# A change to a kernel

A Trainium2 kernel in Tile. Each change is traced through the code before it is run; then its result is given, and at the end why.

## The kernel

This version passes the check below.

~~~python
from contextlib import ExitStack
import concourse.bass as bass
import concourse.tile as tile
from concourse import mybir
from concourse.masks import make_identity
from concourse._compat import with_exitstack
F32 = mybir.dt.float32
AF = mybir.ActivationFunctionType
OP = mybir.AluOpType
AX = mybir.AxisListType
PSUM = bass.MemoryType.PSUM
P = 128
LN_EPS = 1e-5
GAT_NEG = -9000000000000000.0
FLOW_NEG = -1e16
BIG = 3.0e38
@with_exitstack
def gnn_stack_kernel(
    ctx: ExitStack,
    tc: tile.TileContext,
    x: bass.AP,
    adj: bass.AP,
    w_self: bass.AP,
    w_nbr: bass.AP,
    bias0: bass.AP,
    net_params: bass.AP,
    w_gat: bass.AP,
    a_gat: bass.AP,
    w_heads: bass.AP,
    b_heads: bass.AP,
    w_out: bass.AP,
    b_out: bass.AP,
    out: bass.AP,
):
    nc = tc.nc
    B, N, F = x.shape
    C = N // P
    H, _, D = w_heads.shape
    G = min(8, B)
    NG = B // G
    F2 = 2 * F
    const = ctx.enter_context(tc.tile_pool(name="const", bufs=1))
    xpool = ctx.enter_context(tc.tile_pool(name="xpool", bufs=1))
    tiny = ctx.enter_context(tc.tile_pool(name="tiny", bufs=4))
    ident = const.tile([P, P], F32, name="ident")
    make_identity(nc, ident)
    adj_p = const.tile([P, C, C, P], F32, name="adj_p")
    setup_ctx = ExitStack()
    setup = setup_ctx.enter_context(tc.tile_pool(name="setup", bufs=1))
    adj_raw = setup.tile([P, C, N], F32, name="adj_raw")
    nc.sync.dma_start(adj_raw, adj.rearrange("(p c) m -> p c m", c=C))
    xs = []
    for g in range(NG):
        xg = xpool.tile([P, G, C, F], F32, name=f"x{g}")
        step = 2 if g == 0 else G
        for k in range(0, G, step):
            nc.scalar.dma_start(
                xg[:, k : k + step],
                x[g * G + k : g * G + k + step].rearrange("b (p c) f -> p b c f", c=C),
            )
        xs.append(xg)
    def load_blockdiag(src, name, pool=setup):
        t = pool.tile([P, F2], F32, name=name)
        nc.vector.memset(t, 0.0)
        for k in range(2):
            nc.gpsimd.dma_start(t[k * F : (k + 1) * F, k * F : (k + 1) * F], src)
        return t
    ws2 = load_blockdiag(w_self, "ws2")
    wn2 = load_blockdiag(w_nbr, "wn2")
    net = net_params.rearrange("(l f g) -> l f g", f=F, g=F)
    wl2 = [load_blockdiag(net[i], f"wl2_{i}") for i in range(net.shape[0])]
    wg2 = load_blockdiag(w_gat, "wg2", const)
    def load_row(src, name):
        t = setup.tile([P, F], F32, name=name)
        nc.gpsimd.dma_start(
            t, bass.AP(tensor=src.tensor, offset=src.offset, ap=[[0, P], [1, F]])
        )
        return t
    bias0_b = load_row(bias0, "bias0_b")
    a12 = const.tile([P, 2], F32, name="a12")
    b_out2 = const.tile([P, 1], F32, name="b_out2")
    wh_sb = const.tile([P, H, D], F32, name="wh_sb")
    for k in range(2):
        rows = slice(k * F, (k + 1) * F)
        nc.gpsimd.dma_start(a12[rows, :], a_gat.rearrange("(o f) -> f o", f=F))
        nc.gpsimd.dma_start(b_out2[rows, :], b_out.rearrange("(f o) -> f o", o=1))
        nc.gpsimd.dma_start(wh_sb[rows], w_heads.rearrange("h f d -> f h d"))
    wo_sb = const.tile([P, H, F], F32, name="wo_sb")
    nc.gpsimd.dma_start(wo_sb, w_out.rearrange("(h d) f -> d h f", d=D))
    bh_raw = setup.tile([H, D], F32, name="bh_raw")
    nc.gpsimd.dma_start(bh_raw, b_heads)
    eps = const.tile([P, 1], F32, name="eps")
    nc.vector.memset(eps, LN_EPS)
    for c in range(C):
        nc.vector.tensor_copy(adj_p[:, c], adj_raw[:, c].rearrange("p (q k) -> p k q", k=C))
    wgT2 = const.tile([P, F2], F32, name="wgT2")
    bh = const.tile([P, H], F32, name="bh")
    adj_t_ctx = ExitStack()
    adj_t_pool = adj_t_ctx.enter_context(tc.tile_pool(name="adjt", bufs=1))
    adj_t = adj_t_pool.tile([P, C, N], F32, name="adj_t")
    with tc.tile_pool(name="ps_setup", bufs=2, space=PSUM) as ps:
        for k in range(C):
            pt = ps.tile([P, N], F32, name="pt")
            for c in range(C):
                nc.tensor.transpose(pt[:, c * P : (c + 1) * P], adj_p[:, c, k, :], ident)
            nc.vector.tensor_copy(adj_t[:, k, :], pt)
        pw = ps.tile([P, N], F32, name="pt")
        nc.tensor.transpose(pw[:, :P], wg2, ident)
        nc.vector.tensor_copy(wgT2, pw[:, :P])
        pb = ps.tile([P, N], F32, name="pt")
        nc.tensor.transpose(pb[:, :H], bh_raw, ident[:H, :H])
        nc.vector.tensor_copy(bh, pb[:, :H])
    def stats(sq_tile, width, g):
        xg = xs[g]
        nb = G * C
        x3 = xg.rearrange("p b c f -> p (b c) f")
        mean = tiny.tile([P, nb], F32, name="mean", bufs=NG + 1)
        nc.vector.tensor_reduce(mean, x3, AX.X, OP.add)
        nc.vector.tensor_scalar(mean, mean, 1.0 / F, None, op0=OP.mult)
        var = tiny.tile([P, nb], F32, name="var")
        for part in range(0, nb, width):
            cols = slice(part, part + width)
            sq = sq_tile([P, width, F])
            nc.vector.tensor_tensor(
                sq, x3[:, cols], mean[:, cols, None].to_broadcast([P, width, F]), OP.subtract
            )
            nc.gpsimd.tensor_tensor(sq, sq, sq, OP.mult)
            nc.vector.tensor_reduce(var[:, cols], sq, AX.X, OP.add)
        std = tiny.tile([P, nb], F32, name="std")
        nc.scalar.activation(std, var, AF.Sqrt, bias=eps, scale=1.0 / F)
        rstd = tiny.tile([P, nb], F32, name="rstd", bufs=NG + 1)
        nc.vector.reciprocal(rstd, std)
        return mean, rstd
    def norm(pool, g, j, st):
        mean, rstd = (t[:, :, :, None].to_broadcast([P, 2, C, F]) for t in st)
        h = pool.tile([P, C, 2, F], F32, name="hn")
        hv = h.rearrange("p c k f -> p k c f")
        nc.vector.tensor_tensor(hv, xs[g][:, 2 * j : 2 * j + 2], mean, OP.subtract)
        for k in range(2):
            nc.vector.scalar_tensor_tensor(
                hv[:, k], hv[:, k], 0.0, rstd[:, k], op0=OP.max, op1=OP.mult
            )
        return h
    def pair_transpose(ps_pool, sb_tile, h, tag, evac, ps_tag="ps"):
        pt = ps_pool.tile([P, N], F32, name=f"{tag}_ps", tag=ps_tag)
        for c in range(C):
            nc.tensor.transpose(pt[:, c * P : (c + 1) * P], h[:, c], ident)
        t = sb_tile(tag)
        evac(t, pt)
        return t
    gat_stats = [None] * (B // 2)
    with (
        tc.tile_pool(name="ln_a", bufs=3) as lnp,
        tc.tile_pool(name="h_a", bufs=6) as hap,
        tc.tile_pool(name="work_a", bufs=3) as wk,
        tc.tile_pool(name="ps_a", bufs=4, space=PSUM) as ps_t,
        tc.tile_pool(name="ps_o", bufs=4, space=PSUM) as ps_o,
    ):
        def pair_of(i):
            b = 2 * i
            return xs[b // G][:, b % G : b % G + 2]
        class Norm:
            def __init__(self, i):
                self.i = i
            def a(self):
                x4 = pair_of(self.i)
                self.mean = tiny.tile([P, 2, C], F32, name="mean2", bufs=B // 2 + 6)
                nc.vector.tensor_reduce(self.mean, x4, AX.X, OP.add)
                nc.vector.tensor_scalar(self.mean, self.mean, 1.0 / F, None, op0=OP.mult)
                self.h = hap.tile([P, C, 2, F], F32, name="hn")
                self.hv = self.h.rearrange("p c k f -> p k c f")
                nc.vector.tensor_tensor(
                    self.hv, x4, self.mean[:, :, :, None].to_broadcast([P, 2, C, F]),
                    OP.subtract,
                )
                self.sq = lnp.tile([P, 2, C, F], F32, name="sq")
                nc.scalar.activation(self.sq, self.hv, AF.Square)
            def b(self):
                var = tiny.tile([P, 2, C], F32, name="var2")
                nc.vector.tensor_reduce(var, self.sq, AX.X, OP.add)
                self.std = tiny.tile([P, 2, C], F32, name="std2")
                nc.scalar.activation(self.std, var, AF.Sqrt, bias=eps, scale=1.0 / F)
            def c(self):
                self.rstd = tiny.tile([P, 2, C], F32, name="rstd2", bufs=B // 2 + 6)
                nc.vector.reciprocal(self.rstd, self.std)
            def relu(self):
                for k in range(2):
                    nc.vector.scalar_tensor_tensor(
                        self.hv[:, k], self.hv[:, k], 0.0,
                        self.rstd[:, k, :, None].to_broadcast([P, C, F]),
                        op0=OP.max, op1=OP.mult,
                    )
        def neighbours(lhs, tag):
            p = ps_t.tile([P, N], F32, name=f"{tag}_ps", tag="ps")
            for k in range(C):
                nc.tensor.matmul(
                    p, lhsT=lhs(k), rhs=adj_t[:, k, :], start=(k == 0), stop=(k == C - 1)
                )
            t = wk.tile([P, N], F32, name=tag)
            nc.scalar.copy(t, p)
            return t
        def project(terms, tag):
            p = ps_o.tile([P, C, 2, F], F32, name=tag, tag="po")
            for c in range(C):
                for i, (t, w) in enumerate(terms):
                    nc.tensor.matmul(
                        p[:, c],
                        lhsT=t[:, c * P : (c + 1) * P],
                        rhs=w,
                        start=(i == 0),
                        stop=(i == len(terms) - 1),
                    )
            return p
        M = B // 2
        n0, n1, n2, nt1b = {}, {}, {}, {}
        def ends(i):
            po = project([(nt1b.pop(i), wl2[1])], "po1b")
            x4 = pair_of(i)
            for k in range(2):
                nc.vector.scalar_tensor_tensor(
                    x4[:, k], po[:, :, k, :], 0.0, x4[:, k], op0=OP.max, op1=OP.add
                )
        def norms(some):
            some = [n for n in some if n is not None]
            for n in some:
                n.a()
            for n in some:
                n.b()
            for n in some:
                n.c()
            for n in some:
                if n.relu_too:
                    n.relu()
        def make(store, i, relu_too=True):
            if 0 <= i < M:
                store[i] = Norm(i)
                store[i].relu_too = relu_too
                return store[i]
        norms([make(n0, 0)])
        norms([make(n0, 1)])
        for k in range(M + 4):
            l0, l1 = k < M, 0 <= k - 2 < M
            if l1:
                h = n1.pop(k - 2).h
                nt1 = neighbours(lambda c: h[:, c], "nt1")
            if 0 <= k - 3 < M:
                ends(k - 3)
            if l0:
                n = n0.pop(k)
                nc.gpsimd.tensor_tensor(
                    pair_of(k).rearrange("p k c f -> p (k c) f"),
                    pair_of(k).rearrange("p k c f -> p (k c) f"),
                    bias0_b[:, None, :].to_broadcast([P, 2 * C, F]),
                    OP.add,
                )
                ht = pair_transpose(
                    ps_t, lambda n: wk.tile([P, N], F32, name=n), n.h, "ht0", nc.scalar.copy
                )
                nt0 = neighbours(lambda c: n.h[:, c], "nt0")
            if l1:
                po = project([(nt1, wl2[0])], "po1a")
                z = wk.tile([P, C, F2], F32, name="z")
                nc.scalar.activation(z, po.rearrange("p c b f -> p c (b f)"), AF.Relu)
            if l0:
                po = project([(ht, ws2), (nt0, wn2)], "po0")
            if l1:
                nt1b[k - 2] = neighbours(lambda c: z[:, c, :], "nt1b")
            norms([make(n2, k - 4, False), make(n1, k - 1), make(n0, k + 2)])
            if l0:
                x4 = pair_of(k)
                nc.vector.tensor_tensor(x4, x4, po.rearrange("p c k f -> p k c f"), OP.add)
            if 0 <= k - 4 < M:
                n = n2.pop(k - 4)
                gat_stats[k - 4] = (n.mean, n.rstd)
    adj_t_ctx.close()
    setup_ctx.close()
    pbuf = ctx.enter_context(tc.tile_pool(name="pbuf", bufs=2))
    def row_pair(name):
        return wk.tile([P, 2, N], F32, name=name, tag="row", bufs=H + 3)
    wk = ctx.enter_context(tc.tile_pool(name="work_b", bufs=2))
    dram = ctx.enter_context(
        tc.tile_pool(name="dram", bufs=3, space=bass.MemoryType.DRAM)
    )
    ps_s = ctx.enter_context(tc.tile_pool(name="ps_s", bufs=2, space=PSUM))
    ps_m = ctx.enter_context(tc.tile_pool(name="ps_m", bufs=3, space=PSUM))
    ps_v = ctx.enter_context(tc.tile_pool(name="ps_v", bufs=1, space=PSUM))
    adj_f = adj_p.rearrange("p c k q -> p c (k q)")
    neg = const.tile([P, C, N], F32, name="neg")
    nc.vector.tensor_scalar(neg, adj_f, 0.0, GAT_NEG, op0=OP.is_le, op1=OP.mult)
    flow_neg = const.tile([P, C, N], F32, name="flow_neg")
    nc.vector.tensor_scalar(flow_neg, adj_f, 0.0, FLOW_NEG, op0=OP.is_equal, op1=OP.mult)
    least = const.tile([P, B * C + 1], F32, name="least")
    least_out = const.tile([P, B // 2], F32, name="least_out")
    recs = [const.tile([P, 32], F32, name=f"rec{i}") for i in range(2)]
    for rec in recs:
        nc.gpsimd.memset(rec, 0.0)
    m2 = const.tile([P, H, F], F32, name="m2")
    wa = const.tile([P, 2], F32, name="wa")
    wa1 = const.tile([P, 2], F32, name="wa1")
    wa2 = const.tile([P, P], F32, name="wa2")
    whT = wk.tile([P, H, 2, F], F32, name="whT", tag="s_att", bufs=3)
    pt = ps_m.tile([P, H, F], F32, name="whT_ps", tag="m")
    for h in range(H):
        nc.tensor.transpose(pt[:, h], wh_sb[:F, h, :], ident[:F, :F])
    for k in range(2):
        nc.vector.tensor_copy(whT[:, :, k], pt)
    pm = ps_m.tile([P, H, F], F32, name="m2_ps", tag="m")
    for h in range(H):
        nc.tensor.matmul(
            pm[:, h],
            lhsT=whT[:, h].rearrange("p k f -> p (k f)"),
            rhs=whT[:, h, 0],
            start=True,
            stop=True,
        )
    nc.vector.tensor_copy(m2, pm)
    nc.vector.tensor_reduce(
        least[:, B * C :], m2.rearrange("p h f -> p (h f)"), AX.X, OP.min,
        apply_absolute_value=True,
    )
    pa = ps_m.tile([P, 2], F32, name="wa_ps", tag="m")
    nc.tensor.matmul(pa, lhsT=wg2, rhs=a12, start=True, stop=True)
    nc.vector.tensor_copy(wa, pa)
    nc.vector.memset(wa1, 0.0)
    for k in range(2):
        rows = slice(k * F, (k + 1) * F)
        nc.vector.tensor_copy(wa1[rows, k : k + 1], wa[rows, 0:1])
    nc.vector.memset(wa2, 1.0)
    nc.vector.tensor_scalar(wa2, wa2, wa[:, 1:2], None, op0=OP.mult)
    def leaky(t):
        nc.vector.scalar_tensor_tensor(t, t, 0.01, t, op0=OP.mult, op1=OP.max)
    def halves(k):
        return slice(k * F, (k + 1) * F)
    class Pair:
        general = False
        def begin(self):
            self.p = pbuf.tile([P, 2, C, N], F32, name="p_att")
            self.sum = tiny.tile([P, 2, C], F32, name="sum_att")
            self.negmax = tiny.tile([P, 2, C], F32, name="negmax")
        def prep_pe(self, step):
            pass
        def prep_late(self, step):
            pass
        def leads(self, off):
            return False
        def row_halves(self, off):
            pass
        def end_pe(self, step):
            pass
        def end_late(self, step):
            pass
        def scores(self, r):
            pass
        def finish_rows(self, r, s, t, ns):
            def exp(k):
                nc.scalar.activation(
                    self.p[:, k, r, :], ns[k], AF.Exp,
                    bias=self.negmax[:, k, r : r + 1], scale=-1.0,
                    accum_out=self.sum[:, k, r : r + 1],
                )
            for k in range(2):
                nc.vector.tensor_tensor_reduce(
                    out=ns[k], in0=s[k], in1=t[k], scale=-1.0, scalar=BIG,
                    op0=OP.add, op1=OP.min, accum_out=self.negmax[:, k, r : r + 1],
                )
                if k == 0:
                    exp(0)
            return lambda: exp(1)
        def transpose(self, j):
            pt = pbuf.tile([P, 2, N], F32, name="pt_att", bufs=3)
            self.pts = getattr(self, "pts", []) + [pt]
            ps = [ps_m.tile([P, 2, C, F], F32, name="pt_ps", tag="m") for half in range(2)]
            for k in range(2):
                for r in range(C):
                    for half in range(2):
                        nc.tensor.transpose(
                            ps[half][:, k, r],
                            self.p[halves(half), k, r, j * P : (j + 1) * P],
                            ident[halves(half), halves(half)],
                        )
            pth = pt.rearrange("p k (r half q) -> p k r half q", r=C, half=2)
            for half in range(2):
                nc.scalar.copy(pth[:, :, :, half, :], ps[half])
        def values(self, j):
            pt = self.pts.pop(0)
            if j == 0:
                self.av = ps_v.tile([P, N], F32, name="av")
            for k in range(2):
                nc.tensor.matmul(
                    self.av[halves(k), :], lhsT=self.v(k, j), rhs=pt[:, k, :],
                    start=(j == 0), stop=(j == C - 1),
                )
        def recips(self):
            rec = recs[0]
            recs.append(recs.pop(0))
            nc.vector.reciprocal(rec[:, : 2 * C], self.sum.rearrange("p k r -> p (k r)"))
            rect = tiny.tile([P, 32], F32, name="rect")
            nc.vector.transpose(rect, rec)
            row = dram.tile([2 * C, P], F32, name="rec_row")
            for q in range(P // 32):
                nc.sync.dma_start(
                    row[:, q * 32 : (q + 1) * 32], rect[q * 32 : q * 32 + 2 * C, :]
                )
            self.recb = wk.tile([P, N], F32, name="recb")
            for k in range(2):
                nc.sync.dma_start(
                    self.recb[halves(k), :],
                    row[k * C : (k + 1) * C]
                    .rearrange("(o r) p -> o (r p)", o=1)
                    .to_broadcast([F, N]),
                )
        def normalize(self):
            self.o = wk.tile([P, N], F32, name="o_att")
            nc.vector.tensor_tensor(self.o, self.av, self.recb, OP.mult)
        def back_pe(self, t):
            self.back_ps = ps_m.tile([P, C, 2, F], F32, name="back_ps", tag="m")
            for c in range(C):
                nc.tensor.transpose(
                    self.back_ps[:, c], t[:, c * P : (c + 1) * P], ident
                )
        def back_late(self, b, to=None):
            xb = xs[b // G][:, b % G : b % G + 2]
            to = xb if to is None else to
            nc.vector.tensor_tensor(
                to, xb, self.back_ps.rearrange("p c k f -> p k c f"), OP.add
            )
            return to
    class Gat(Pair):
        def __init__(self, b):
            self.b = b
        def prep_late(self, step):
            b = self.b
            if step == -1:
                self.h = norm(wk, b // G, (b % G) // 2, gat_stats[b // 2])
            elif step == 1:
                self.e1 = tiny.tile([P, C, 2], F32, name="e1")
                nc.vector.tensor_scalar(self.e1, self.e1_ps, -0.8, None, op0=OP.mult)
            elif step == 2:
                for k in range(2):
                    nc.vector.tensor_scalar(self.e2s[k], self.e2[k], 0.2, None, op0=OP.mult)
        def prep_pe(self, step):
            if step == 0:
                self.ht_wh = row_pair("ht_wh")
                self.ht = pair_transpose(
                    ps_m, lambda n: self.ht_wh[:, 0], self.h, "ht2", nc.scalar.copy, "m"
                )
            elif step == 1:
                pv = ps_m.tile([P, C, F2], F32, name="wh_ps", tag="m")
                for c in range(C):
                    nc.tensor.matmul(
                        pv[:, c], lhsT=self.ht[:, c * P : (c + 1) * P], rhs=wgT2,
                        start=True, stop=True,
                    )
                self.wh = self.ht_wh[:, 1].rearrange("p (c g) -> p c g", c=C)
                nc.scalar.copy(self.wh, pv)
                self.e1_ps = ps_m.tile([P, C, 2], F32, name="e1_ps", tag="m")
                for c in range(C):
                    nc.tensor.matmul(
                        self.e1_ps[:, c], lhsT=self.ht[:, c * P : (c + 1) * P], rhs=wa1,
                        start=True, stop=True,
                    )
            elif step == 2:
                e2, e2s = row_pair("e2"), row_pair("e2s")
                self.e2 = [e2[:, k] for k in range(2)]
                self.e2s = [e2s[:, k] for k in range(2)]
                for k in range(2):
                    ps = ps_m.tile([P, N], F32, name="e2_ps", tag="m")
                    nc.tensor.matmul(
                        ps, lhsT=wa2[halves(k), :], rhs=self.ht[halves(k), :],
                        start=True, stop=True,
                    )
                    nc.scalar.copy(self.e2[k], ps)
        def soft(self, r, mid):
            if r == 0:
                self.begin()
            l = wk.tile([P, 2, N], F32, name="l_att", tag="s_att", bufs=3)
            for k in range(2):
                nc.vector.scalar_tensor_tensor(
                    l[:, k], self.e2s[k], self.e1[:, r, k : k + 1], self.e2[k],
                    op0=OP.add, op1=OP.max,
                )
                if k == 0:
                    mid()
            l = [l[:, k] for k in range(2)]
            return self.finish_rows(r, l, [neg[:, r]] * 2, l)
        def v(self, k, j):
            return self.wh[:, j, halves(k)]
        def end_pe(self, step):
            if step == 1:
                nc.scalar.activation(self.lo, self.lo, AF.Exp)
            elif step == 2:
                self.back_pe(self.lo)
            elif step == 4 and self.b % G == G - 2:
                mean, var = Gat.sums
                self.std = tiny.tile([P, G, C], F32, name="std3")
                nc.scalar.activation(self.std, var, AF.Sqrt, bias=eps, scale=1.0 / F)
        def end_late(self, step):
            b = self.b
            if step == 0:
                self.lo_sq = row_pair("lo_sq")
                self.lo = self.lo_sq[:, 0]
                nc.vector.tensor_scalar(self.lo, self.o, 0.0, None, op0=OP.min)
            elif step == 1:
                nc.vector.scalar_tensor_tensor(
                    self.lo, self.lo, -1.0, self.o, op0=OP.add, op1=OP.max
                )
            elif step == 2:
                xb = self.back_late(b)
                if b % G == 0:
                    Gat.sums = [
                        tiny.tile([P, G, C], F32, name=n, bufs=NG + 1)
                        for n in ("mean3", "var3")
                    ]
                mean = Gat.sums[0][:, b % G : b % G + 2]
                nc.vector.tensor_reduce(mean, xb, AX.X, OP.add)
                nc.vector.tensor_scalar(mean, mean, 1.0 / F, None, op0=OP.mult)
                self.sq = self.lo_sq[:, 1].rearrange("p (k c f) -> p k c f", k=2, c=C)
                nc.vector.tensor_tensor(
                    self.sq, xb, mean[:, :, :, None].to_broadcast([P, 2, C, F]), OP.subtract
                )
                nc.gpsimd.tensor_tensor(self.sq, self.sq, self.sq, OP.mult)
            elif step == 3:
                nc.vector.tensor_reduce(
                    Gat.sums[1][:, b % G : b % G + 2], self.sq, AX.X, OP.add
                )
            elif step == 4 and b % G == G - 2:
                rstd = tiny.tile([P, G, C], F32, name="rstd3", bufs=NG + 1)
                nc.vector.reciprocal(rstd, self.std)
                flow_stats.append(
                    [t.rearrange("p b c -> p (b c)") for t in (Gat.sums[0], rstd)]
                )
    def flow_rows(u, r, mid):
        ps = u.s_ps.pop(r)
        s = wk.tile([P, 2, N], F32, name="s_att", bufs=3)
        nc.vector.tensor_tensor(
            s, ps, adj_f[:, r, None, :].to_broadcast([P, 2, N]), OP.mult
        )
        mid()
        s = [s[:, k] for k in range(2)]
        if Pair.general:
            t = row_pair("t_att")
            t = [t[:, k] for k in range(2)]
            for k in range(2):
                nc.vector.tensor_scalar(
                    t[k], s[k], 0.0, FLOW_NEG, op0=OP.is_equal, op1=OP.mult
                )
        else:
            t = [flow_neg[:, r]] * 2
        return u.finish_rows(r, s, t, s)
    def flow_scores(u, r, g, x):
        ps = ps_s.tile([P, 2, N], F32, name="s_ps")
        u.s_ps[r] = ps
        for k in range(2):
            nc.tensor.matmul(
                ps[:, k], lhsT=g[halves(k), r * P : (r + 1) * P], rhs=x[halves(k), :],
                start=True, stop=True,
            )
    class Heads(Pair):
        hn = {}
        hx = {}
        cat = {}
        def __init__(self, b, i):
            self.b, self.i = b, i
            self.s_ps = {}
        def prep_late(self, step):
            b = self.b
            if step == -2 and self.i == 0:
                mean, rstd = flow_stats[b // G]
                cols = slice((b % G) * C, (b % G + 1) * C)
                h = wk.tile([P, C, 2, F], F32, name="hn3", bufs=3)
                nc.vector.tensor_tensor(
                    h[:, :, 0, :], xs[b // G][:, b % G],
                    mean[:, cols, None].to_broadcast([P, C, F]), OP.subtract,
                )
                nc.vector.scalar_tensor_tensor(
                    h[:, :, 0, :], h[:, :, 0, :], 0.0,
                    rstd[:, cols, None].to_broadcast([P, C, F]), op0=OP.max, op1=OP.mult,
                )
                nc.gpsimd.tensor_copy(h[:, :, 1, :], h[:, :, 0, :])
                nc.vector.tensor_reduce(
                    least[:, b * C : (b + 1) * C], h[:, :, 0, :], AX.X, OP.max
                )
                Heads.hn[b] = h
        def prep_pe(self, step):
            b, i = self.b, self.i
            if step == -1 and i == 0:
                Heads.hx[b] = pair_transpose(
                    ps_m, lambda n: wk.tile([P, N], F32, name=n), Heads.hn[b], "hx",
                    nc.scalar.copy, "m",
                )
        def leads(self, off):
            return off == END + 1 or off == -C and self.i % 2 == 0
        def row_halves(self, off):
            b, i = self.b, self.i
            if off == -C:
                pss = [ps_m.tile([P, N], F32, name="g_ps", tag="m") for k in range(2)]
                for k in range(2):
                    u = self.pair[k]
                    u.x = Heads.hx[b]
                    u.hnv = Heads.hn[b]
                    nc.tensor.matmul(
                        pss[k],
                        lhsT=m2[halves(k), 2 * u.i : 2 * u.i + 2, :].rearrange(
                            "p h f -> p (h f)"
                        ),
                        rhs=u.x[halves(k), :],
                        start=True,
                        stop=True,
                    )
                for k in range(2):
                    u = self.pair[k]
                    u.g = wk.tile([P, N], F32, name="g", bufs=4)
                    nc.scalar.copy(u.g, pss[k])
            else:
                pss = []
                for k in range(2):
                    h = 2 * i + k
                    ps = ps_m.tile([P, N], F32, name="y_ps", tag="m")
                    nc.tensor.matmul(
                        ps, lhsT=wh_sb[halves(k), h, :], rhs=self.o[halves(k), :],
                        start=True, stop=True,
                    )
                    pss.append(ps)
                self.cat = row_pair("cat")
                for k in range(2):
                    h = 2 * i + k
                    nc.scalar.activation(
                        self.cat[:, k], pss[k], AF.Identity, bias=bh[:, h : h + 1], scale=1.0
                    )
                    Heads.cat[b, h] = self.cat[:, k]
        def scores(self, r):
            flow_scores(self, r, self.g, self.x)
        def soft(self, r, mid):
            if r == 0:
                self.begin()
            return flow_rows(self, r, mid)
        def v(self, k, j):
            return self.hnv[:, j, k, :]
        def end_late(self, step):
            if step == 2:
                leaky(self.cat)
    class Out(Pair):
        def __init__(self, b):
            self.b = b
            self.s_ps = {}
        def prep_pe(self, step):
            b = self.b
            h = step + 2 * C - 2
            if h == 0:
                self.gps = ps_m.tile([P, N], F32, name="gT_ps", tag="m")
            if 0 <= h < H:
                for k in range(2):
                    nc.tensor.matmul(
                        self.gps[halves(k), :], lhsT=wo_sb[:, h, :],
                        rhs=Heads.cat[b + k, h], start=(h == 0), stop=(h == H - 1),
                    )
            if h == H - 1:
                self.gT = wk.tile([P, N], F32, name="gT", bufs=1)
                nc.scalar.copy(self.gT, self.gps)
            elif h == H:
                ps = ps_m.tile([P, C, P], F32, name="gV_ps", tag="m")
                for c in range(C):
                    nc.tensor.transpose(ps[:, c], self.gT[:, c * P : (c + 1) * P], ident)
                self.gV = wk.tile([P, C, P], F32, name="gV", bufs=1)
                nc.scalar.copy(self.gV, ps)
        def prep_late(self, step):
            if step == 2 and not Pair.general:
                nc.vector.tensor_reduce(
                    least_out[:, self.b // 2 : self.b // 2 + 1], self.gT, AX.X, OP.min,
                    apply_absolute_value=True,
                )
            elif step == 3 and self.b == B - 2 and not Pair.general:
                Out.again = any_zero()
        def scores(self, r):
            flow_scores(self, r, self.gT, self.gT)
        def soft(self, r, mid):
            if r == 0:
                self.begin()
            return flow_rows(self, r, mid)
        def v(self, k, j):
            return self.gV[:, j, halves(k)]
        def end_pe(self, step):
            if step == 1:
                nc.scalar.activation(self.o, self.o, AF.Identity, bias=b_out2, scale=1.0)
            elif step == 2:
                self.back_pe(self.o)
        def end_late(self, step):
            if step == 1:
                leaky(self.o)
            elif step == 2:
                xb = row_pair("y")[:, 0].rearrange("p (k c f) -> p k c f", k=2, c=C)
                self.back_late(self.b, xb)
                for k in range(2):
                    nc.sync.dma_start(
                        out[self.b + k].rearrange("(p c) f -> p c f", c=C), xb[:, k]
                    )
    TR = C + 1
    VA = TR + 1
    END = VA + C - 1
    def run(units):
        units = units + [None] * 4
        def at(k, off, span=C):
            for u in range(len(units)):
                if units[u] and 0 <= k - u * C - off < span:
                    yield units[u], k - u * C - off
        exps = []
        def led_in(k):
            for u, j in at(k, -3 * C, 3 * C + END + 5):
                if u.leads(j - 3 * C):
                    yield u, j - 3 * C
        def slot(k):
            for u, r in at(k, -1):
                u.scores(r)
            led = list(led_in(k))
            for u, off in led:
                u.row_halves(off)
            while exps:
                exps.pop(0)()
            def transposes():
                for u, j in at(k, TR):
                    u.transpose(j)
            if not led:
                transposes()
            for u, j in at(k, VA):
                u.values(j)
            for u, j in at(k, -3 * C, 3 * C):
                u.prep_pe(j - 2 * C)
            if led:
                transposes()
            for u, j in at(k, END, 5):
                u.end_pe(j)
            def mid():
                for u, j in at(k, END, 1):
                    u.normalize()
            now = list(at(k, 0))
            for u, r in now:
                exps.append(u.soft(r, mid))
            if not list(led_in(k + 1)):
                while exps:
                    exps.pop(0)()
            if not now:
                mid()
            for u, j in at(k, END, 5):
                u.end_late(j)
            for u, j in at(k, TR, 1):
                u.recips()
            for u, j in at(k, -3 * C, 3 * C):
                u.prep_late(j - 2 * C)
        with tc.manual_schedule(
            engines={
                mybir.EngineType.PE,
                mybir.EngineType.DVE,
                mybir.EngineType.Activation,
            }
        ):
            for k in range(-3 * C, len(units) * C):
                slot(k)
    def any_zero():
        def across(src, rows, name):
            ps = ps_m.tile([P, P], F32, name=name, tag="m")
            n = src.shape[0]
            nc.tensor.transpose(ps[:rows, :n], src, ident[:n, :n])
            return ps[:rows, :n]
        own = tiny.tile([P, 1], F32, name="own")
        nc.vector.tensor_reduce(own, least, AX.X, OP.min)
        two = tiny.tile([1, 2], F32, name="two")
        nc.vector.tensor_reduce(two[:, 0:1], across(own, 1, "own_ps"), AX.X, OP.min)
        best = tiny.tile([B // 2, 2], F32, name="best")
        nc.vector.tensor_reduce(
            best,
            across(least_out, B // 2, "out_ps").rearrange("b (k f) -> b k f", k=2),
            AX.X, OP.max,
        )
        worst = tiny.tile([B // 2, 1], F32, name="worst")
        nc.vector.tensor_reduce(worst, best, AX.X, OP.min)
        nc.vector.tensor_reduce(
            two[:, 1:2], across(worst, 1, "worst_ps"), AX.X, OP.min
        )
        flag = tiny.tile([1, 1], F32, name="flag")
        nc.vector.tensor_reduce(flag, two, AX.X, OP.min)
        again = tiny.tile([1, 1], mybir.dt.int32, name="again")
        nc.vector.tensor_scalar(again, flag, 0.0, None, op0=OP.is_equal)
        return again
    flow_stats = []
    flow = []
    due = []
    for b in range(B):
        heads = [Heads(b, i) for i in range(H // 2)]
        for i, u in enumerate(heads):
            u.pair = heads[i // 2 * 2 : i // 2 * 2 + 2]
            flow.append(u)
            if due and due[0][0] == (b, i):
                flow.append(Out(due.pop(0)[1]))
        if b % 2 == 1:
            due.append(((b + 1, 2), b - 1))
    flow += [None, None, None, Out(B - 2)]
    run([Gat(b) for b in range(0, B, 2)] + flow)
    again = nc.values_load(Out.again[0:1, 0:1])
    Pair.general = True
    with tc.If(again):
        run(flow)
_INS = [
    "x", "adj",
    "L0_gnn_weight_self", "L0_gnn_weight_neighbor", "L0_gnn_bias",
    "L1_gnn_net_params",
    "L2_gnn_W", "L2_gnn_a",
    "L3_gnn_Wh", "L3_gnn_bh", "L3_gnn_W_out", "L3_gnn_b_out",
]
def kernel(**inputs):
    import numpy as _np
    import concourse.bacc as _bacc
    import concourse.tile as _tile
    from concourse import mybir as _mybir
    from concourse.bass_utils import run_bass_kernel_spmd as _run
    nc = _bacc.Bacc("TRN2", target_bir_lowering=False, num_devices=1)
    arrays, args = {}, []
    for name in _INS:
        a = _np.ascontiguousarray(inputs[name])
        arrays[f"in_{name}_dram"] = a
        args.append(
            nc.dram_tensor(
                f"in_{name}_dram", a.shape, _mybir.dt.from_np(a.dtype), kind="ExternalInput"
            ).ap()
        )
    shape = tuple(inputs["x"].shape)
    args.append(nc.dram_tensor("out_0_dram", shape, _mybir.dt.float32, kind="ExternalOutput").ap())
    with _tile.TileContext(nc) as tc:
        gnn_stack_kernel(tc, *args)
    r = _run(nc, [arrays], core_ids=[0])
    return r.results[0]["out_0_dram"]
~~~

## The check

Each version is built for the chip and then run in the instruction-level simulator with its race detector on. The run must end, and the outputs must be finite and agree with the reference within bounds. A version can fail by a data race, a semaphore race, a deadlock, NaN or inf, wrong values, a read of memory that it has not written, or a refusal by the build. The simulator fills memory that was never written with NaN and refuses most reads of bytes that still belong to an earlier tile. Tile gives a tile its slot at its first write; tiles of one tag take their slots in the order in which the code first writes them, while other ready work may be reordered; a deadlock over slots is found when the kernel is built. The race detector takes semaphore waits and drains, with what follows from them, as order. Queue order serves between TensorE's matmuls and transposes, except in the row-tile case below; on another engine it does not order a compute instruction's write after an earlier compute instruction's read, whatever the distance. It also counts as data races, when nothing orders them, two engines on one PSUM bank and 32-partition quadrant, reads included; two matmuls from different row tiles of one tiling mode into one bank and quadrant; and two Pool instructions in which different Q7 cores both read or both write the same 16 partitions, the cores being counted from each operand's start partition. A wait on an engine's compute instruction covers its earlier compute instructions. Most reads of SBUF or PSUM bytes last written under another tensor's name are refused, padding included.

## Change 1, to the kernel above

~~~diff
--- before.py
+++ after.py
@@ -133,7 +133,7 @@
         return mean, rstd
     def norm(pool, g, j, st):
         mean, rstd = (t[:, :, :, None].to_broadcast([P, 2, C, F]) for t in st)
-        h = pool.tile([P, C, 2, F], F32, name="hn")
+        h = pool.tile([P, C, 2, F], F32, name="hn", bufs=3)
         hv = h.rearrange("p c k f -> p k c f")
         nc.vector.tensor_tensor(hv, xs[g][:, 2 * j : 2 * j + 2], mean, OP.subtract)
         for k in range(2):
@@ -567,7 +567,7 @@
             if step == -2 and self.i == 0:
                 mean, rstd = flow_stats[b // G]
                 cols = slice((b % G) * C, (b % G + 1) * C)
-                h = wk.tile([P, C, 2, F], F32, name="hn3", bufs=3)
+                h = wk.tile([P, C, 2, F], F32, name="hn3", tag="hn", bufs=3)
                 nc.vector.tensor_tensor(
                     h[:, :, 0, :], xs[b // G][:, b % G],
                     mean[:, cols, None].to_broadcast([P, C, F]), OP.subtract,
@@ -609,7 +609,7 @@
                     )
                 for k in range(2):
                     u = self.pair[k]
-                    u.g = wk.tile([P, N], F32, name="g", bufs=4)
+                    u.g = wk.tile([P, N], F32, name="g", bufs=3)
                     nc.scalar.copy(u.g, pss[k])
             else:
                 pss = []
@@ -643,9 +643,9 @@
         def __init__(self, b):
             self.b = b
             self.s_ps = {}
-        def prep_pe(self, step):
+        def product(self, off):
             b = self.b
-            h = step + 2 * C - 2
+            h = off + 2 * C + 2
             if h == 0:
                 self.gps = ps_m.tile([P, N], F32, name="gT_ps", tag="m")
             if 0 <= h < H:
@@ -655,9 +655,10 @@
                         rhs=Heads.cat[b + k, h], start=(h == 0), stop=(h == H - 1),
                     )
             if h == H - 1:
-                self.gT = wk.tile([P, N], F32, name="gT", bufs=1)
+                self.gT = wk.tile([P, N], F32, name="gT", bufs=LATE + 1)
                 nc.scalar.copy(self.gT, self.gps)
-            elif h == H:
+        def prep_pe(self, step):
+            if step == 2:
                 ps = ps_m.tile([P, C, P], F32, name="gV_ps", tag="m")
                 for c in range(C):
                     nc.tensor.transpose(ps[:, c], self.gT[:, c * P : (c + 1) * P], ident)
@@ -669,8 +670,6 @@
                     least_out[:, self.b // 2 : self.b // 2 + 1], self.gT, AX.X, OP.min,
                     apply_absolute_value=True,
                 )
-            elif step == 3 and self.b == B - 2 and not Pair.general:
-                Out.again = any_zero()
         def scores(self, r):
             flow_scores(self, r, self.gT, self.gT)
         def soft(self, r, mid):
@@ -685,7 +684,9 @@
             elif step == 2:
                 self.back_pe(self.o)
         def end_late(self, step):
-            if step == 1:
+            if step == 0 and self.b == B - 2 and not Pair.general:
+                Out.again = any_zero()
+            elif step == 1:
                 leaky(self.o)
             elif step == 2:
                 xb = row_pair("y")[:, 0].rearrange("p (k c f) -> p k c f", k=2, c=C)
@@ -694,10 +695,11 @@
                     nc.sync.dma_start(
                         out[self.b + k].rearrange("(p c) f -> p c f", c=C), xb[:, k]
                     )
+    LATE = 3
     TR = C + 1
     VA = TR + 1
     END = VA + C - 1
-    def run(units):
+    def run(units, products):
         units = units + [None] * 4
         def at(k, off, span=C):
             for u in range(len(units)):
@@ -723,6 +725,8 @@
                 transposes()
             for u, j in at(k, VA):
                 u.values(j)
+            for n, u in products:
+                u.product(k - n * C)
             for u, j in at(k, -3 * C, 3 * C):
                 u.prep_pe(j - 2 * C)
             if led:
@@ -784,21 +788,32 @@
     flow_stats = []
     flow = []
     due = []
+    products = []
+    late = []
     for b in range(B):
         heads = [Heads(b, i) for i in range(H // 2)]
         for i, u in enumerate(heads):
             u.pair = heads[i // 2 * 2 : i // 2 * 2 + 2]
             flow.append(u)
             if due and due[0][0] == (b, i):
-                flow.append(Out(due.pop(0)[1]))
+                out_unit = Out(due.pop(0)[1])
+                products.append((len(flow), out_unit))
+                if out_unit.b < B - 2 - 2 * LATE:
+                    flow.append(out_unit)
+                else:
+                    late.append(out_unit)
         if b % 2 == 1:
             due.append(((b + 1, 2), b - 1))
-    flow += [None, None, None, Out(B - 2)]
-    run([Gat(b) for b in range(0, B, 2)] + flow)
+    last = Out(B - 2)
+    flow += late
+    products.append((len(flow), last))
+    flow.append(last)
+    gat = [Gat(b) for b in range(0, B, 2)]
+    run(gat + flow, [(len(gat) + n, u) for n, u in products])
     again = nc.values_load(Out.again[0:1, 0:1])
     Pair.general = True
     with tc.If(again):
-        run(flow)
+        run(flow, products)
 _INS = [
     "x", "adj",
     "L0_gnn_weight_self", "L0_gnn_weight_neighbor", "L0_gnn_bias",
~~~

### Trace

1. The diff in order.
 - `norm`: tag "hn" in `wk` gets `bufs=3`.
 - `Heads.prep_late`: "hn3" moves under tag "hn", 3 slots.
 - `row_halves`: tag "g" goes from 4 slots to 3.
 - `Out`: the head products leave `prep_pe` for `product(off)`, with `h = off + 2 * C + 2`. "gT" gets `LATE + 1` = 4 slots. `prep_pe` keeps the transposes into "gV_ps" and the copy into "gV", now at `step == 2`.
 - `any_zero()` moves from `prep_late` step 3 to `end_late` step 0 of the last `Out`.
 - `run(units, products)`: a product loop on PE and ACT, between `values` and `prep_pe`.
 - Flow: three `Out` units are held back and placed, adjacent, before the last one, where three `None` stood.

2. Constants. "gT" fills 128 partitions from two halves of `F`, so F = 64. `[P, N]` in one PSUM bank and `ps_m` tiles of `[P, 2, C, F]` fit N = 512, C = 4. The old code made `gV` at `h == H` within steps up to 3, and the new one makes it at step 2, where the old h is 2 + 8 - 2 = 8, so H = 8. TR = 5, VA = 6, END = 9. With `off` = k - 4u, a `prep` step equals off + 4.

3. Does the product formula keep its time? Old h = step + 6 = off + 10. New h = off + 8 + 2 = off + 10. For heads of the second graph at units s to s+3, n = s + 7 and product h runs in slot 4s + 18 + h. `cat` of heads 2i and 2i+1 is written at off 10 and made leaky at off 11, slot 4(s+i) + 11. The tightest is h = 6: leaky in slot 4s + 23, read in slot 4s + 24. For the last `Out`, the three held-back units fill the places of the `None` entries, so n is again s + 7. Every read follows its write in code order.

4. Does "hn" have room with Gat and Heads sharing 3 slots? A Gat `h` is written at off -5 and transposed at off -4, so it is short lived. A Heads `h` lives from slot 4u - 6 to the last `values` of head unit 3, about 4u + 21, or 4u + 25 with an `Out` between. The next graph's comes at 4u + 10 or 4u + 14, and the one after no sooner than 4u + 26. Two Heads tiles and one short Gat tile fit. The shapes are equal, so no stale bytes enter through padding.

5. Does "g" with 3 slots block? A pair writes two tiles in slot 4u - 4. The first is read by `scores` in slots 4u - 1 to 4u + 2, the second through 4u + 6. The next pair writes in slot 4u + 4: one slot is held by neither tile of this pair, and the first tile's last read is in slot 4u + 2, earlier in PE's code order. At that moment one old and two new tiles live, exactly 3. With an `Out` between the units, the second is read through 4u + 10 and the next pair writes in slot 4u + 8; again 3. This fits.

6. Does "gT" hold? The held-back units are those with b >= B - 8, that is B-8, B-6 and B-4, and the last is B-2. Their four gT tiles are all live until late, and 4 slots hold them. The tile before these, of B-10, is read by its own `scores` long before. Space: two "hn" tiles of 2 KiB and one "g" of 2 KiB go away, while three more "gT" of 2 KiB come, a net of zero per partition.

7. Does "gV" hold, now that `Out` units are adjacent? Its line stands between the hunks unaltered: `self.gV = wk.tile([P, C, P], F32, name="gV", bufs=1)`. It is written by `nc.scalar.copy(self.gV, ps)` at step 2, off = -2. It is read through `return self.gV[:, j, halves(k)]` in `values(j)`, at off 6 to 9. For an `Out` at unit p the write is in slot 4p - 2 and the last read in slot 4p + 9.

8. In the old order another `Out` came no sooner than many units later, so the one slot was always free: nine units for regular ones, 4p + 34 against 4p + 9. In the new order units p and p + 1 are both `Out`. The second writes its gV in slot 4(p + 1) - 2 = 4p + 2. The first has its reads in slots 4p + 6, 4p + 7, 4p + 8 and 4p + 9. The single slot is still owned when the second tile's first write comes.

9. Can the copy simply be delayed? `run` issues everything inside `tc.manual_schedule` with PE, DVE and Activation listed, so these engines keep the code's order. The Trainium skill's PSUM page states that the ScalarE queue is strict FIFO. The ACT copy of slot 4p + 2 needs the release of the first gV, hence the PE matmuls of `values(3)` in slot 4p + 9. These read `pt`, filled by `nc.scalar.copy(pth[:, :, :, half, :], ps[half])` in slots 4p + 5 to 4p + 8, on the same ACT queue behind the waiting copy. Their transposes also need row r = 3, whose exp runs on ACT from slot 4p + 3. So the copy waits on work queued after itself.

10. Does any line give the second tile another slot, or skip one? No tag or pool differs, both tiles are made by the one line, and the wait cannot be met earlier, since `values` for j = 0 to 3 all read gV. With B at least 4 at least one held-back unit precedes the last, so the adjacency does not depend on the size.

11. The remaining place: `any_zero()` at off 9 of the last unit. `least_out` is filled at step 2 (off -2) of each `Out`, all earlier, and four trailing `None` units give slots up to off 15. `Out.again` is set before `values_load`. This closes.

12. Weighing: product timing, "hn", "g", "gT" and the moved test close. The one-slot "gV" under adjacent `Out` units forms a cycle on the ACT queue on every schedule that keeps the listed engines' order. The forecast is a deadlock over slots, found when the kernel is built.

Verdict before the run: it deadlocks (chance of passing: 4 in 100).

### Result

The version deadlocked.

~~~text
DeadlockException: Deadlock detected!
Tile pt_ps_27489 (needed by I-27491, InstMatmult from kernel.py::376) is waiting for a slot of tag 'm' of pool 'ps_m' (bufs=3); all of that tag's slots are held by gT_ps_27477, gV_ps_27480, pt_ps_27488.
Tile gV_27485 (needed by I-27486, InstTensorCopy from kernel.py::666) is waiting for a slot of tag 'gV' (without tag= or offset=, a tile's tag is its name) of pool 'work_b' (bufs=1); all of that tag's slots are held by gV_27321.
If the tiles on a line above must be live at the same time, raise bufs= for their tag or give some of them another tag.
  line 842, in kernel: with _tile.TileContext(nc) as tc:
~~~

## Trying a fix

Steps 7 to 9 found this: `gV_27485`, copied by I-27486, waits for the only slot of 'gV', held by `gV_27321`. `pt_ps_27489` waits behind `gV_ps_27480`, stuck with that copy. A repair must supply slots for three overlapping gV tiles.

~~~diff
--- before.py
+++ after.py
@@ -663,5 +663,5 @@
                 for c in range(C):
                     nc.tensor.transpose(ps[:, c], self.gT[:, c * P : (c + 1) * P], ident)
-                self.gV = wk.tile([P, C, P], F32, name="gV", bufs=1)
+                self.gV = wk.tile([P, C, P], F32, name="gV", bufs=LATE)
                 nc.scalar.copy(self.gV, ps)
         def prep_late(self, step):
~~~

For adjacent units p to p + 3, the first three gV tiles overlap; the fourth is written in slot 4p + 10, after the first's last read in 4p + 9. Three slots therefore suffice. They cost 4 KiB more per partition. If B is 32, the count reaches about 207 KiB of roughly 208, which is the main risk. `ps_m` keeps three slots, but its waits then end at earlier copies on ACT. Chance of passing: 83 in 100.

The patched version was refused by the build.

~~~text
ValueError: Not enough space for pool "work_b" with 94 kb per partition, max_allocated=0 in MemoryType.SB. There was 91.1875 kb per partition left
  Pool allocated at kernel.py:280
  line 843, in kernel: gnn_stack_kernel(tc, *args)
~~~

### A second try, on top of the first

The run shows that the first patch fell short: its lifetimes were not tested, because `work_b` asks for 94 kb per partition and 91.1875 kb are left. The 94 are 44 for "row", 12 "s_att", 8 "gT", 6 each "hn", "g" and "gV", and 4 each "hx", "recb" and "o_att"; the forecast's total missed "hx". A repair must drop at least 4 kb and still avoid the gV wait. `gT` needs only LATE tiles: B-8's last score is in slot 4p + 2, before B-2's gT is written in 4p + 9. `gV` at off -2 is early, since `values` starts at off 6. Made with the last scores, at off 2, unit u + 2 writes in slot 4u + 10, after u's last read in 4u + 9, so two tiles suffice.

~~~diff
--- before.py
+++ after.py
@@ -656,12 +656,13 @@
                     )
             if h == H - 1:
-                self.gT = wk.tile([P, N], F32, name="gT", bufs=LATE + 1)
+                self.gT = wk.tile([P, N], F32, name="gT", bufs=LATE)
                 nc.scalar.copy(self.gT, self.gps)
-        def prep_pe(self, step):
-            if step == 2:
+        def scores(self, r):
+            flow_scores(self, r, self.gT, self.gT)
+            if r == C - 1:
                 ps = ps_m.tile([P, C, P], F32, name="gV_ps", tag="m")
                 for c in range(C):
                     nc.tensor.transpose(ps[:, c], self.gT[:, c * P : (c + 1) * P], ident)
-                self.gV = wk.tile([P, C, P], F32, name="gV", bufs=LATE)
+                self.gV = wk.tile([P, C, P], F32, name="gV", bufs=2)
                 nc.scalar.copy(self.gV, ps)
         def prep_late(self, step):
@@ -671,6 +672,4 @@
                     apply_absolute_value=True,
                 )
-        def scores(self, r):
-            flow_scores(self, r, self.gT, self.gT)
         def soft(self, r, mid):
             if r == 0:
~~~

The pool falls to 90 kb, under 91.1875. Each gT and gV slot is released by reads earlier in PE's code order, so the ACT copies wait on nothing behind them. The new risk is `gV_ps` in `ps_m` at the start of a slot, beside the long-lived `gT_ps` and before `row_halves`; its copy comes before any later need of that slot. An untested hazard elsewhere in the change remains possible. Chance of passing: 85 in 100.

The patched version passed the check.

The run confirms two gV tiles, made at off 2, and LATE gT tiles for the check; the patched version was not run on a chip. The patch cures the fault. It gives up the early gV copy and one gT slot of the change. The first forecast's count of "about 207 KiB" was too low: the pool asked for 2.8125 kb more than was left, which whole tiles of 2 kb round up to a drop of 4 kb. Its "must supply slots for three overlapping gV tiles" holds while the copy is made at off -2; at off 2 only two overlap.

## Why change 1 failed

The message gives the rule: a tile's first write needs a free slot of its tag. `tc.manual_schedule` keeps the code's order on ACT and PE, so a release that depends on work queued behind the waiting copy never comes. Before the change, the nine positions from one `Out` unit to the next protected the single gV slot.

The first patch had a fault of its own, space: a pool's slots, summed over its tags, must fit what is left per partition. Change 1 itself asked for 90 kb and fitted.

On a chip. The build stops while the instructions are being ordered, so no program exists and nothing reaches a chip.

The trace in hindsight. Step 9 decided it, with steps 7 and 8 supplying the slots. The message also shows PE blocked on tag 'm', which the trace did not describe; the trace's own path through the ACT queue closes without that.

Step 6 is false where it says that the four gT tiles "are all live until late": B-8's is last read in slot 4p + 2, before B-2's is written in 4p + 9, so three slots hold them. Its count of net zero is right, but the first try showed that 4 kb more did not fit.

Step 11 is false: "slots up to off 15". The last unit has index len(units) - 5 and the loop ends at slot 4·len(units) - 1, so off reaches 19. `any_zero()` at off 9 fits either way.

C = 4 and H = 8 in step 2 are inferred, since no input shape is printed. The patched version keeps the shared "hn", "g" with 3 slots and the moved test, so those doubts close for the check.

To carry over. When units of a hand-ordered pipeline are moved next to each other, take each tag with its `bufs=`, and at a tile's first write count the earlier tiles of the tag whose last read is queued behind that write or depends on work queued behind it: they must be fewer than `bufs=`. Before adding slots, sum the pool over all its tags.
